# A change to a kernel

A Trainium2 kernel in raw Bass. Each change is traced through the code before it is run; then its result is given, and at the end why.

## The inputs

From the reference program:

~~~python
kernel_name = 'mk_dlrm_tower_d1_rec_r8_59fab8'
~~~

The reference program's inputs, by name, type and shape:

~~~text
dense_ctx: float32 [512, 16]
ids: int32 [512, 39]
tbl_0: float32 [1250, 64]
tbl_1: float32 [12500, 64]
tbl_2: float32 [1250, 64]
tbl_3: float32 [1250, 64]
tbl_4: float32 [1000, 64]
tbl_5: float32 [1000, 64]
tbl_6: float32 [125000, 64]
tbl_7: float32 [12500, 64]
tbl_8: float32 [1250, 64]
tbl_9: float32 [125000, 64]
tbl_10: float32 [1250, 64]
tbl_11: float32 [1000, 64]
tbl_12: float32 [12500, 64]
tbl_13: float32 [1000, 64]
tbl_14: float32 [1000, 64]
tbl_15: float32 [12500, 64]
tbl_16: float32 [1000, 64]
tbl_17: float32 [125000, 64]
tbl_18: float32 [1250, 64]
tbl_19: float32 [1000, 64]
tbl_20: float32 [12500, 64]
tbl_21: float32 [1250, 64]
tbl_22: float32 [1000, 64]
tbl_23: float32 [1250, 64]
tbl_24: float32 [1000, 64]
tbl_25: float32 [1250, 64]
tbl_26: float32 [1000, 64]
tbl_27: float32 [1250, 64]
tbl_28: float32 [1000, 64]
tbl_29: float32 [12500, 64]
tbl_30: float32 [1250, 64]
tbl_31: float32 [1000, 64]
tbl_32: float32 [1250, 64]
tbl_33: float32 [12500, 64]
tbl_34: float32 [1250, 64]
tbl_35: float32 [1250, 64]
tbl_36: float32 [1000, 64]
tbl_37: float32 [1000, 64]
tbl_38: float32 [1000, 64]
W_top1: float32 [757, 512]
b_top1: float32 [512]
W_top2: float32 [512, 256]
b_top2: float32 [256]
W_top3: float32 [256, 1]
~~~

## The kernel

This version passes the check below.

~~~python
from contextlib import ExitStack
import numpy as np
import concourse.bass as bass
from concourse import mybir
P = 128
BATCH, NUM_FIELDS, DIM, DENSE = 512, 39, 64, 16
HIDDEN1, HIDDEN2 = 512, 256
TILES = BATCH // P
SPLIT = 3
SET = 32
BLOCKS = {0: 10, 1: 98, 2: 10, 3: 10, 4: 8, 5: 8, 6: 977, 7: 98, 8: 10, 9: 977, 10: 10, 11: 8, 12: 98,
          13: 8, 14: 8, 15: 98, 16: 8, 17: 977, 18: 10, 19: 8, 20: 98, 21: 10, 22: 8, 23: 10, 24: 8,
          25: 10, 26: 8, 27: 10, 28: 8, 29: 98, 30: 10, 31: 8, 32: 10, 33: 98, 34: 10, 35: 10, 36: 8,
          37: 8, 38: 8}
WIDE, NARROW = 10, 8
SMALL = [f for f in range(NUM_FIELDS) if BLOCKS[f] == NARROW] + [f for f in range(NUM_FIELDS) if BLOCKS[f] == WIDE]
LARGE = [f for f in range(NUM_FIELDS) if BLOCKS[f] > WIDE]
NS, NL = len(SMALL), len(LARGE)
GROUPS = [(0, 5, NARROW), (5, 5, NARROW), (10, 5, NARROW), (15, 4, WIDE), (19, 4, WIDE), (23, 3, WIDE), (26, 3, WIDE)]
FIRST_BLOCK = [sum(n * b for _, n, b in GROUPS[:g]) for g in range(len(GROUPS) + 1)]
ALL_BLOCKS = FIRST_BLOCK[-1]
SET_START = [0, 10, 19, NS]
PLACE = {}
for _i, _f in enumerate(SMALL):
    _s = max(s for s in range(3) if SET_START[s] <= _i)
    PLACE[_f] = SET * _s + SPLIT * (_i - SET_START[_s])
for _i, _f in enumerate(LARGE):
    PLACE[_f] = SET * 3 + SPLIT * _i
CHUNK_PAIRS = [105, 128, 128, 128, 128, 124]
CHUNK_ROWS = [CHUNK_PAIRS[0] + DENSE + 1] + CHUNK_PAIRS[1:]
CHUNKS = len(CHUNK_PAIRS)
def chunks_of_pairs():
    small = {f: n for n, f in enumerate(SMALL)}
    late = [GROUPS[g][0] for g in (3, 4, 5, 6)]
    both_small, one_large = [[] for _ in range(5)], [[] for _ in range(5)]
    for i in range(NUM_FIELDS):
        for j in range(i + 1, NUM_FIELDS):
            stage = sum(max(small.get(i, -1), small.get(j, -1)) >= n for n in late)
            (both_small if i in small and j in small else one_large)[stage].append((i, j))
    middle = both_small[1] + both_small[2]
    queue = (both_small[0] + middle[:128] + one_large[0] + one_large[1] + one_large[2] + middle[128:]
             + both_small[3] + one_large[3] + both_small[4] + one_large[4])
    assert len(queue) == sum(CHUNK_PAIRS) == NUM_FIELDS * (NUM_FIELDS - 1) // 2
    return [queue[sum(CHUNK_PAIRS[:c]):sum(CHUNK_PAIRS[:c + 1])] for c in range(CHUNKS)]
QUADS = -(-NS // 2)
HALF_SUMMED, HALF_WIDTH = (1, 2), 8
ACT_SUMMED = {4: [1], 5: [0]}
STEPS = [((0,), 0, 4), ((2,), 0, 2), ((1,), 0, 4), ((3,), 0, 2), ((2, 3), 2, 3), ((4,), 0, 3), ((5,), 0, 3),
         ((2, 3, 4, 5), 3, 4)]
SELECTOR = {c: 1 + 2 * n for n, c in enumerate(dict.fromkeys(c for chunks, _, _ in STEPS for c in chunks))}
FIRST_SELECTORS = 5
HALVES = 2
TURNS = [(0, 64, 0, 4), (96, 128, 0, 2), (0, 96, 0, 4), (96, 128, 2, 3), (64, 96, 0, 4), (64, 96, 0, 4),
         (96, 128, 3, 4)]
def build(nc, ids, tables, large, consts, selectors, quad_w, w1, w2, dense_t, out):
    fp32, bf16, i32 = mybir.dt.float32, mybir.dt.bfloat16, mybir.dt.int32
    ALU, ACT, AX = mybir.AluOpType, mybir.ActivationFunctionType, mybir.AxisListType
    with ExitStack() as ctx:
        def sb(name, shape, dt):
            return ctx.enter_context(nc.sbuf_tensor(name, shape, dt))
        def sem(name):
            return ctx.enter_context(nc.semaphore(name))
        n_ids = TILES * NS
        ids_sb = sb("ids_sb", [P, TILES * NL + 2 * n_ids], i32)
        gather_ids = ids_sb[:, 0:TILES * NL]
        block_ids = ids_sb[:, TILES * NL:TILES * NL + n_ids]
        flat_ids = ids_sb[:, TILES * NL + n_ids:]
        block_of = sb("block_of", [P, n_ids], i32)
        row_of = sb("row_of", [P, n_ids], i32)
        row_sq = sb("row_sq", [P, n_ids], i32)
        row_sq_digit = sb("row_sq_digit", [P, 2, n_ids], i32)
        digits = sb("digits", [P, 3, n_ids], bf16)
        query = sb("query", [3, NS * BATCH], bf16)
        quad_w_sb = sb("quad_w_sb", [3, P], bf16)
        consts_sb = sb("consts_sb", [P, 1 + WIDE + 4 + P], fp32)
        one_minus_sq = consts_sb[:, 0:1]
        block_iota = consts_sb[:, 1:1 + WIDE]
        b2_sb = consts_sb[:, 1 + WIDE:3 + WIDE]
        w3_sb = consts_sb[:, 3 + WIDE:5 + WIDE]
        ident_f = consts_sb[:, 5 + WIDE:]
        sel_sb = sb("sel_sb", [P, 2 * CHUNKS + 1, P], bf16)
        ident = sel_sb[:, 0, :]
        tables_sb = sb("tables_sb", [P, ALL_BLOCKS, DIM], fp32)
        gathered = sb("gathered", [P, TILES, NL, DIM], fp32)
        row_sums = sb("row_sums", [P, ALL_BLOCKS], fp32)
        row_rest = sb("row_rest", [P, ALL_BLOCKS], fp32)
        row_parts = sb("row_parts", [P, SPLIT * ALL_BLOCKS], bf16)
        large_sums = sb("large_sums", [P, TILES, NL], fp32)
        large_rest = sb("large_rest", [P, TILES, NL], fp32)
        onehot = sb("onehot", [P, NS, BATCH], bf16)
        mask = sb("mask", [P, TILES * ALL_BLOCKS], bf16)
        masked = sb("masked", [P, 2, 512], fp32)
        parts = sb("parts", [P, TILES, P], bf16)
        parts_t = sb("parts_t", [P, BATCH], bf16)
        zeros = sb("zeros", [P, 512], bf16)
        left = sb("left", [P, 2, 512], fp32)
        z = sb("z", [P, CHUNKS, BATCH], fp32)
        w1_sb = sb("w1_sb", [P, CHUNKS, HIDDEN1], fp32)
        w2_sb = sb("w2_sb", [P, HIDDEN1 // P, HIDDEN2], fp32)
        h1 = sb("h1", [P, HIDDEN1 // P, BATCH], fp32)
        h2 = sb("h2", [P, HIDDEN2 // P, BATCH], fp32)
        warm = sb("warm", [P, 1], fp32)
        y = sb("y", [1, BATCH], fp32)
        h1_ps = ctx.enter_context(nc.psum_tensor("h1_ps", [P, HIDDEN1 // P, 512], fp32))
        pair_ps = ctx.enter_context(nc.psum_tensor("pair_ps", [P, 2, 512], fp32))
        look_ps = ctx.enter_context(nc.psum_tensor("look_ps", [P, 512], fp32))
        turn_ps = ctx.enter_context(nc.psum_tensor("turn_ps", [P, 512], fp32))
        turn_bf = turn_ps[:, :].bitcast(bf16)
        def half_ps(g):
            return pair_ps[:, g % 2, 0:2 * GROUPS[g][2] * HALF_WIDTH].rearrange("p (c w) -> p c w", w=HALF_WIDTH)
        def quad_banks(u):
            return h1_ps[:, 2 * (u % 2):2 * (u % 2) + 2, :]
        h2_ps = [look_ps, turn_ps]
        y_ps = h1_ps[0:1, 0:HALVES, 0:BATCH // HALVES]
        ids_loaded = sem("ids_loaded")
        consts_loaded = sem("consts_loaded")
        quad_w_loaded = sem("quad_w_loaded")
        sel_loaded = [sem(f"sel_loaded_{n}") for n in range(2)]
        tables_loaded = [[sem(f"tables_loaded_{g}_{half}") for half in range(2)] for g in range(len(GROUPS))]
        w1_loaded = [sem(f"w1_loaded_{c}") for c in range(CHUNKS)]
        w2_loaded = sem("w2_loaded")
        dense_loaded = sem("dense_loaded")
        query_loaded = sem("query_loaded")
        rows_gathered = [sem(f"rows_gathered_{t}") for t in range(TILES)]
        out_stored = sem("out_stored")
        warmup_ready = sem("warmup_ready")
        zeros_set = sem("zeros_set")
        dve_steps = sem("dve_steps")
        digits_ready = sem("digits_ready")
        quads_ready = sem("quads_ready")
        half_summed = sem("half_summed")
        rows_summed = sem("rows_summed")
        rows_summed_act = sem("rows_summed_act")
        onehots_ready = sem("onehots_ready")
        row_parts_ready = sem("row_parts_ready")
        lookups_ready = sem("lookups_ready")
        lookups_masked = sem("lookups_masked")
        small_parts_ready = sem("small_parts_ready")
        large_parts_ready = sem("large_parts_ready")
        turned = sem("turned")
        parts_t_ready = sem("parts_t_ready")
        pairs_selected = sem("pairs_selected")
        left_copied = sem("left_copied")
        z_ready = sem("z_ready")
        layer1_done = sem("layer1_done")
        h1_ready = [sem(f"h1_ready_{m}") for m in range(HIDDEN1 // P)]
        layer2_done = sem("layer2_done")
        h2_ready = [sem(f"h2_ready_{m}") for m in range(HIDDEN2 // P)]
        layer3_done = sem("layer3_done")
        y_ready = sem("y_ready")
        block = ctx.enter_context(nc.Block())
        @block.sync
        def _(sp):
            sp.dma_start(ids_sb[:, :], ids).then_inc(ids_loaded, 16)
            issued = []
            def load(dst, src, loaded):
                if len(issued) >= 3:
                    sp.wait_ge(issued[-3], 16)
                sp.dma_start(dst, src).then_inc(loaded, 16)
                issued.append(loaded)
            def load_tables(g):
                (_, count, blocks), a = GROUPS[g], FIRST_BLOCK[g]
                middle = a + count // 2 * blocks
                for n, part in enumerate((slice(a, middle), slice(middle, FIRST_BLOCK[g + 1]))):
                    load(tables_sb[:, part, :], tables[:, part, :], tables_loaded[g][n])
            def load_w1(c):
                load(w1_sb[:, c, :], w1[:, c, :], w1_loaded[c])
            load_tables(0)
            sp.wait_ge(digits_ready, 1)
            for k in range(3):
                sp.dma_start(query[k:k + 1, :].rearrange("k (p n) -> k p n", p=P), digits[:, k, :])\
                  .then_inc(query_loaded, 16)
            load_tables(1)
            load_tables(2)
            load_tables(3)
            load(sel_sb[:, 0:FIRST_SELECTORS, :], selectors[:, 0:FIRST_SELECTORS, :], sel_loaded[0])
            load(z[CHUNK_PAIRS[0]:CHUNK_ROWS[0], 0, :], dense_t, dense_loaded)
            load_w1(0)
            load_tables(4)
            load(sel_sb[:, FIRST_SELECTORS:, :], selectors[:, FIRST_SELECTORS:, :], sel_loaded[1])
            load_w1(2)
            load_tables(5)
            load_w1(1)
            load_tables(6)
            for c in range(3, CHUNKS):
                load_w1(c)
            load(w2_sb[:, :, :], w2, w2_loaded)
            sp.wait_ge(y_ready, 2)
            sp.dma_start(out.rearrange("b a -> a b"), y[:, :]).then_inc(out_stored, 16)
            sp.wait_ge(out_stored, 16)
        @block.gpsimd
        def _(pool):
            pool.memset(zeros[:, :], 0.0).then_inc(warmup_ready, 1)
            pool.memset(parts[:, :, :], 0.0).then_inc(zeros_set, 1)
            pool.memset(parts_t[:, :], 0.0).then_inc(zeros_set, 1)
            pool.wait_ge(ids_loaded, 16)
            for t in range(TILES):
                for n in range(NL):
                    k = t * NL + n
                    pool.indirect_dma_start(
                        out=gathered[:, t, n, :], out_offset=None, in_=large[n],
                        in_offset=bass.IndirectOffsetOnAxis(ap=gather_ids[:, k:k + 1], axis=0))\
                        .then_inc(rows_gathered[t], 16)
        @block.scalar
        def _(act):
            act.dma_start(consts_sb[:, :], consts).then_inc(consts_loaded, 16)
            act.dma_start(quad_w_sb[:, :], quad_w).then_inc(quad_w_loaded, 16)
            act.wait_ge(consts_loaded, 16)
            nc.scalar.activation(warm[:, :], one_minus_sq, ACT.Relu)
            def make_onehots(first, end):
                for u in range(first, end):
                    fields = min(2, NS - 2 * u)
                    act.wait_ge(quads_ready, u + 1)
                    nc.scalar.activation(onehot[:, 2 * u:2 * u + fields, :], quad_banks(u)[:, 0:fields, :], ACT.Relu,
                                         bias=one_minus_sq).then_inc(onehots_ready, 1)
            def sum_field_rows(g, f):
                _, count, blocks = GROUPS[g]
                act.wait_ge(tables_loaded[g][f >= count // 2], 16)
                for c in range(FIRST_BLOCK[g] + f * blocks, FIRST_BLOCK[g] + (f + 1) * blocks):
                    last = nc.scalar.activation(tables_sb[:, c, :], tables_sb[:, c, :], ACT.Copy,
                                                accum_out=row_sums[:, c:c + 1])
                last.then_inc(rows_summed_act, 1)
            def copy_turn(n):
                c0, c1, t0, t1 = TURNS[n]
                act.wait_ge(turned, n + 1)
                if n == 0:
                    act.wait_ge(zeros_set, 2)
                nc.scalar.activation(parts_t[c0:c1, t0 * P:t1 * P], turn_bf[c0:c1, t0 * P:t1 * P],
                                     ACT.Copy)\
                  .then_inc(parts_t_ready, 1)
            def copy_left(n):
                chunks, t0, t1 = STEPS[n]
                width = len(chunks) * (t1 - t0) * P
                act.wait_ge(pairs_selected, n + 1)
                if n >= 2:
                    act.wait_ge(z_ready, n - 1)
                nc.scalar.activation(left[:, n % 2, 0:width], pair_ps[:, 0, 0:width], ACT.Copy)\
                  .then_inc(left_copied, 1)
            def relu1(m):
                act.wait_ge(layer1_done, m + 1)
                nc.scalar.activation(h1[:, m, :], h1_ps[:, m, :], ACT.Relu).then_inc(h1_ready[m], 1)
            make_onehots(0, QUADS)
            copy_turn(0)
            copy_left(0)
            sum_field_rows(4, 1)
            copy_turn(1)
            copy_left(1)
            sum_field_rows(5, 0)
            copy_turn(2)
            copy_left(2)
            copy_left(3)
            copy_turn(3)
            copy_left(4)
            copy_turn(4)
            copy_left(5)
            copy_turn(5)
            copy_left(6)
            copy_turn(6)
            copy_left(7)
            relu1(0)
            relu1(2)
            act.wait_ge(layer2_done, 1)
            nc.scalar.activation(h2[:, 0, :], h2_ps[0][:, :], ACT.Relu, bias=b2_sb[:, 0:1]).then_inc(h2_ready[0], 1)
            act.wait_ge(layer3_done, 1)
            nc.scalar.activation(y[:, 0:BATCH // HALVES], y_ps[:, 0, :], ACT.Copy).then_inc(y_ready, 1)
        @block.tensor
        def _(pe):
            def quads(first, end, between=lambda u: keep_warm(2)):
                for u in range(first, end):
                    if u >= 2:
                        pe.wait_ge(onehots_ready, u - 1)
                    for f in range(2 * u, min(2 * u + 2, NS)):
                        last = nc.tensor.matmul(quad_banks(u)[:, f % 2, :], quad_w_sb[:, :],
                                                query[:, f * BATCH:(f + 1) * BATCH], start=True, stop=True)
                    last.then_inc(quads_ready, 1)
                    between(u)
            def half_sum(g, part):
                b = FIRST_BLOCK[g + 1]
                a = b - 2 * GROUPS[g][2]
                products = DIM // HALF_WIDTH
                if part == 0:
                    pe.wait_ge(tables_loaded[g][0], 16)
                    pe.wait_ge(tables_loaded[g][1], 16)
                for k in range(part * products // 2, (part + 1) * products // 2):
                    last = nc.tensor.matmul(half_ps(g), ident_f,
                                            tables_sb[:, a:b, k * HALF_WIDTH:(k + 1) * HALF_WIDTH],
                                            start=(k == 0), stop=(k == products - 1))
                if part == 1:
                    last.then_inc(half_summed, 1)
            def keep_warm(n, bank=turn_ps):
                for _ in range(n):
                    nc.tensor.matmul(bank[:, :], zeros[:, 0:P], zeros[:, :], start=True, stop=True)
            def lookups(g):
                first, count, blocks = GROUPS[g]
                n = SPLIT * blocks
                pe.wait_ge(row_parts_ready, g + 1)
                pe.wait_ge(onehots_ready, (first + count + 1) // 2)
                if g >= 1:
                    pe.wait_ge(lookups_masked, g)
                for t in range(TILES):
                    for f in range(count):
                        at = (t * count + f) * n
                        src = SPLIT * FIRST_BLOCK[g] + f * n
                        last = nc.tensor.matmul(look_ps[:, at:at + n], onehot[:, first + f, t * P:(t + 1) * P],
                                                row_parts[:, src:src + n], start=True, stop=True)
                last.then_inc(lookups_ready, 1)
            def turn(n):
                c0, c1, t0, t1 = TURNS[n]
                for t in range(t0, t1):
                    last = nc.tensor.transpose(turn_bf[c0:c1, t * P:(t + 1) * P], parts[:, t, c0:c1], ident)
                last.then_inc(turned, 1)
            def select(n):
                chunks, t0, t1 = STEPS[n]
                w = (t1 - t0) * P
                rows = {0: 64, 2: 96}.get(n, P)
                if n >= 1:
                    pe.wait_ge(z_ready, n)
                for side in range(2):
                    for i, c in enumerate(chunks):
                        last = nc.tensor.matmul(pair_ps[:, side, i * w:(i + 1) * w], sel_sb[0:rows, SELECTOR[c] + side, :],
                                                parts_t[0:rows, t0 * P:t1 * P], start=True, stop=True)
                last.then_inc(pairs_selected, 1)
            def layer1(n, between=lambda i: None):
                chunks, t0, t1 = STEPS[n]
                last_step = n == len(STEPS) - 1
                pe.wait_ge(z_ready, n + 1)
                for c in chunks:
                    pe.wait_ge(w1_loaded[c], 16)
                order = [(c, m) for c in chunks for m in range(HIDDEN1 // P)]
                if last_step:
                    order.sort(key=lambda cm: cm[1])
                for i, (c, m) in enumerate(order):
                    rows = CHUNK_ROWS[c]
                    last = nc.tensor.matmul(h1_ps[:, m, t0 * P:t1 * P], w1_sb[0:rows, c, m * P:(m + 1) * P],
                                            z[0:rows, c, t0 * P:t1 * P], start=(n == 0), stop=(c == CHUNKS - 1),
                                            skip_group_check=True)
                    if last_step and c == CHUNKS - 1:
                        last.then_inc(layer1_done, 1)
                    between(i)
            def layer2():
                for k in range(HIDDEN1 // P):
                    pe.wait_ge(h1_ready[k], 1)
                    for m in range(HIDDEN2 // P):
                        last = nc.tensor.matmul(h2_ps[m][:, :], w2_sb[:, k, m * P:(m + 1) * P], h1[:, k, :],
                                                start=(k == 0), stop=(k == HIDDEN1 // P - 1))
                        if k == HIDDEN1 // P - 1:
                            last.then_inc(layer2_done, 1)
            def layer3():
                width = BATCH // HALVES
                for k in range(HIDDEN2 // P):
                    pe.wait_ge(h2_ready[k], 1)
                    for half in range(HALVES):
                        last = nc.tensor.matmul(y_ps[:, half, :], w3_sb[:, k:k + 1],
                                                h2[:, k, half * width:(half + 1) * width],
                                                start=(k == 0), stop=(k == HIDDEN2 // P - 1))
                        if k == HIDDEN2 // P - 1:
                            last.then_inc(layer3_done, 1)
            pe.wait_ge(warmup_ready, 1)
            keep_warm(20)
            pe.wait_ge(quad_w_loaded, 16)
            pe.wait_ge(query_loaded, 3 * 16)
            quads(0, 4)
            lookups(0)
            quads(4, 6, lambda u: half_sum(1, u - 4))
            quads(6, 8)
            lookups(1)
            quads(8, 10, lambda u: half_sum(2, u - 8))
            quads(10, 12)
            lookups(2)
            quads(12, QUADS)
            pe.wait_ge(sel_loaded[0], 16)
            pe.wait_ge(small_parts_ready, 3)
            turn(0)
            lookups(3)
            pe.wait_ge(rows_summed, 2)
            pe.wait_ge(parts_t_ready, 1)
            select(0)
            pe.wait_ge(onehots_ready, QUADS)
            keep_warm(3, h1_ps[:, 3, :])
            pe.wait_ge(dense_loaded, 16)
            def pairs_of_early_tiles(i):
                if i == 1:
                    pe.wait_ge(large_parts_ready, 2)
                    turn(1)
                if i == 2:
                    pe.wait_ge(parts_t_ready, 2)
                    select(1)
            layer1(0, pairs_of_early_tiles)
            layer1(1, lambda i: i == 0 and lookups(4))
            pe.wait_ge(small_parts_ready, 5)
            turn(2)
            keep_warm(3, pair_ps[:, 0, :])
            pe.wait_ge(parts_t_ready, 3)
            pe.wait_ge(sel_loaded[1], 16)
            select(2)
            keep_warm(5)
            select(3)
            layer1(2, lambda i: (i == 1 and lookups(5), i == 2 and (pe.wait_ge(large_parts_ready, 3), turn(3))))
            pe.wait_ge(parts_t_ready, 4)
            select(4)
            layer1(3, lambda i: (i == 1 and (pe.wait_ge(small_parts_ready, 6), turn(4)), i == 2 and lookups(6)))
            pe.wait_ge(parts_t_ready, 5)
            select(5)
            layer1(4, lambda i: i == 1 and (pe.wait_ge(small_parts_ready, 7), turn(5)))
            pe.wait_ge(parts_t_ready, 6)
            select(6)
            layer1(5, lambda i: i == 1 and (pe.wait_ge(large_parts_ready, 4), turn(6)))
            pe.wait_ge(parts_t_ready, 7)
            select(7)
            layer1(6)
            layer1(7)
            pe.wait_ge(w2_loaded, 16)
            layer2()
            layer3()
        @block.vector
        def _(dve):
            chain = [0]
            def link(instruction):
                chain[0] += 1
                instruction.then_inc(dve_steps, 1)
                dve.wait_ge(dve_steps, chain[0])
            def split(total, rest, hi, mid, lo, done, between=(lambda: None, lambda: None)):
                nc.vector.tensor_copy(hi, total).then_inc(dve_steps, 1)
                chain[0] += 1
                after_hi = chain[0]
                between[0]()
                dve.wait_ge(dve_steps, after_hi)
                nc.vector.tensor_tensor(rest, total, hi, ALU.subtract).then_inc(dve_steps, 1)
                chain[0] += 1
                after_rest = chain[0]
                between[1]()
                dve.wait_ge(dve_steps, after_rest)
                link(nc.vector.tensor_copy(mid, rest))
                nc.vector.tensor_tensor(lo, rest, mid, ALU.subtract).then_inc(done, 1)
            def sum_rows(g, half):
                _, count, blocks = GROUPS[g]
                mine = [f for f in ((range(count // 2), range(count // 2, count))[half])
                        if f not in ACT_SUMMED.get(g, []) and not (g in HALF_SUMMED and f >= count - 2)]
                first, end = FIRST_BLOCK[g] + mine[0] * blocks, FIRST_BLOCK[g] + (mine[-1] + 1) * blocks
                dve.wait_ge(tables_loaded[g][half], 16)
                nc.vector.tensor_reduce(row_sums[:, first:end], tables_sb[:, first:end, :], op=ALU.add, axis=AX.X)\
                  .then_inc(dve_steps, 1)
                chain[0] += 1
            def sum_halves(g):
                b = FIRST_BLOCK[g + 1]
                dve.wait_ge(half_summed, g)
                nc.vector.tensor_reduce(row_sums[:, b - 2 * GROUPS[g][2]:b], half_ps(g), op=ALU.add, axis=AX.X)\
                  .then_inc(rows_summed, 1)
                dve.wait_ge(rows_summed, g)
            def split_rows(g, between=(lambda: None, lambda: None)):
                _, count, blocks = GROUPS[g]
                a, b = FIRST_BLOCK[g], FIRST_BLOCK[g + 1]
                dve.wait_ge(dve_steps, chain[0])
                if g in ACT_SUMMED:
                    dve.wait_ge(rows_summed_act, sum(len(fs) for h, fs in ACT_SUMMED.items() if h <= g))
                by_part = row_parts[:, SPLIT * a:SPLIT * b].rearrange("p (f s c) -> p f s c", s=SPLIT, c=blocks)
                split(row_sums[:, a:b].rearrange("p (f c) -> p f c", c=blocks),
                      row_rest[:, a:b].rearrange("p (f c) -> p f c", c=blocks),
                      by_part[:, :, 0, :], by_part[:, :, 1, :], by_part[:, :, 2, :], row_parts_ready, between)
            def keep_block(g):
                _, count, blocks = GROUPS[g]
                n = TILES * count
                keep = mask[:, TILES * FIRST_BLOCK[g]:TILES * FIRST_BLOCK[g + 1]].rearrange("p (n c) -> p n c", c=blocks)
                dve.wait_ge(lookups_ready, g + 1)
                nc.vector.tensor_tensor(
                    masked[:, g % 2, 0:n * SPLIT * blocks].rearrange("p (n s c) -> p n s c", s=SPLIT, c=blocks),
                    look_ps[:, 0:n * SPLIT * blocks].rearrange("p (n s c) -> p n s c", s=SPLIT, c=blocks),
                    keep.unsqueeze(2).to_broadcast([P, n, SPLIT, blocks]), ALU.mult).then_inc(lookups_masked, 1)
            def sum_blocks(g):
                first, count, blocks = GROUPS[g]
                place = PLACE[SMALL[first]]
                dve.wait_ge(lookups_masked, g + 1)
                if g in (3, 5, 6):
                    dve.wait_ge(turned, {3: 1, 5: 3, 6: 5}[g])
                with nc.allow_low_precision(reason="a sum of one bfloat16 value and zeros is exact"):
                    nc.vector.tensor_reduce(
                        parts[:, :, place:place + SPLIT * count],
                        masked[:, g % 2, 0:TILES * count * SPLIT * blocks]
                        .rearrange("p (t m c) -> p t m c", t=TILES, c=blocks),
                        op=ALU.add, axis=AX.X).then_inc(small_parts_ready, 1)
            def large_parts(t):
                dve.wait_ge(rows_gathered[t], NL * 16)
                link(nc.vector.tensor_reduce(large_sums[:, t, :], gathered[:, t, :, :], op=ALU.add, axis=AX.X))
                by_part = parts[:, t, 3 * SET:3 * SET + SPLIT * NL].rearrange("p (f s) -> p f s", s=SPLIT)
                split(large_sums[:, t, :], large_rest[:, t, :], by_part[:, :, 0], by_part[:, :, 1], by_part[:, :, 2],
                      large_parts_ready)
            def multiply_pairs(n):
                chunks, t0, t1 = STEPS[n]
                w = (t1 - t0) * P
                rows = min(CHUNK_PAIRS[c] for c in chunks) if len(chunks) == 1 else P
                cols = slice(0, len(chunks) * w)
                dve.wait_ge(left_copied, n + 1)
                nc.vector.tensor_tensor(
                    z[0:rows, chunks[0]:chunks[0] + len(chunks), t0 * P:t1 * P],
                    pair_ps[0:rows, 1, cols].rearrange("p (c w) -> p c w", w=w),
                    left[0:rows, n % 2, cols].rearrange("p (c w) -> p c w", w=w), ALU.mult).then_inc(z_ready, 1)
            def relu1(m):
                dve.wait_ge(layer1_done, m + 1)
                nc.vector.tensor_scalar(h1[:, m, :], h1_ps[:, m, :], 0.0, None, ALU.max).then_inc(h1_ready[m], 1)
            dve.wait_ge(ids_loaded, 16)
            link(nc.vector.tensor_scalar(row_of[:, :], flat_ids, P - 1, None, ALU.bitwise_and))
            nc.vector.tensor_copy(digits[:, 2, :], row_of[:, :])
            link(nc.vector.tensor_tensor(row_sq[:, :], row_of[:, :], row_of[:, :], ALU.mult))
            nc.vector.tensor_scalar(row_sq_digit[:, 0, :], row_sq[:, :], 7, None, ALU.logical_shift_right)
            link(nc.vector.tensor_scalar(row_sq_digit[:, 1, :], row_sq[:, :], P - 1, None, ALU.bitwise_and))
            nc.vector.tensor_copy(digits[:, 0:2, :], row_sq_digit[:, :, :]).then_inc(digits_ready, 1)
            link(nc.vector.tensor_scalar(block_of[:, :], block_ids, 7, None, ALU.logical_shift_right))
            dve.wait_ge(consts_loaded, 16)
            for g0, g1 in ((0, 3), (3, len(GROUPS))):
                a, b, blocks = GROUPS[g0][0], GROUPS[g1 - 1][0] + GROUPS[g1 - 1][1], GROUPS[g0][2]
                n = TILES * (b - a)
                at = TILES * FIRST_BLOCK[g0]
                link(nc.vector.tensor_tensor(
                    mask[:, at:at + n * blocks].rearrange("p (n c) -> p n c", c=blocks),
                    block_of[:, TILES * a:TILES * b].unsqueeze(2).to_broadcast([P, n, blocks]),
                    block_iota[:, 0:blocks].unsqueeze(1).to_broadcast([P, n, blocks]), ALU.is_equal))
            dve.wait_ge(zeros_set, 2)
            sum_rows(0, 0)
            sum_rows(0, 1)
            split_rows(0)
            sum_rows(1, 0)
            sum_rows(1, 1)
            keep_block(0)
            sum_blocks(0)
            sum_rows(2, 0)
            sum_halves(1)
            split_rows(1)
            sum_rows(2, 1)
            keep_block(1)
            sum_blocks(1)
            sum_rows(3, 0)
            sum_halves(2)
            split_rows(2)
            sum_rows(3, 1)
            keep_block(2)
            sum_blocks(2)
            split_rows(3)
            large_parts(0)
            keep_block(3)
            sum_blocks(3)
            multiply_pairs(0)
            large_parts(1)
            sum_rows(4, 0)
            sum_rows(4, 1)
            split_rows(4, (lambda: multiply_pairs(1), lambda: None))
            keep_block(4)
            sum_blocks(4)
            sum_rows(5, 1)
            split_rows(5)
            multiply_pairs(2)
            large_parts(2)
            sum_rows(6, 0)
            multiply_pairs(3)
            sum_rows(6, 1)
            split_rows(6, (lambda: keep_block(5), lambda: sum_blocks(5)))
            multiply_pairs(4)
            keep_block(6)
            sum_blocks(6)
            multiply_pairs(5)
            large_parts(3)
            multiply_pairs(6)
            multiply_pairs(7)
            relu1(1)
            relu1(3)
            dve.wait_ge(layer2_done, 2)
            nc.vector.tensor_scalar(h2[:, 1, :], h2_ps[1][:, :], b2_sb[:, 1:2], 0.0, ALU.add, ALU.max)\
              .then_inc(h2_ready[1], 1)
            dve.wait_ge(layer3_done, 2)
            nc.vector.tensor_copy(y[:, BATCH // HALVES:], y_ps[:, 1, :]).then_inc(y_ready, 1)
def kernel(**inputs):
    import ml_dtypes
    import concourse.bacc as bacc
    from concourse.bass_utils import run_bass_kernel_spmd
    a = {k: np.asarray(v) for k, v in inputs.items()}
    for f in range(NUM_FIELDS):
        assert -(-a[f"tbl_{f}"].shape[0] // P) == BLOCKS[f]
    ids = a["ids"]
    by_tile = ids.reshape(TILES, P, NUM_FIELDS).transpose(1, 0, 2)
    ids_all = np.concatenate(
        [by_tile[:, :, LARGE].reshape(P, -1)]
        + [by_tile[:, :, SMALL[s:s + n]].reshape(P, -1) for s, n, _ in GROUPS]
        + [np.ascontiguousarray(ids[:, SMALL].T).reshape(P, -1)], axis=1)
    def blocked(f):
        rows = a[f"tbl_{f}"]
        padded = np.zeros((BLOCKS[f] * P, DIM), rows.dtype)
        padded[:rows.shape[0]] = rows
        return padded.reshape(BLOCKS[f], P, DIM).transpose(1, 0, 2)
    tables = np.concatenate([blocked(f) for f in SMALL], axis=1)
    chunks = chunks_of_pairs()
    number = {}
    for i in range(NUM_FIELDS):
        for j in range(i + 1, NUM_FIELDS):
            number[i, j] = len(number)
    w1 = np.zeros((P, CHUNKS, HIDDEN1), np.float32)
    selectors = np.zeros((P, 2 * CHUNKS + 1, P), ml_dtypes.bfloat16)
    for c, pairs in enumerate(chunks):
        w1[:len(pairs), c] = a["W_top1"][[number[p] for p in pairs]]
        for r, pair in enumerate(pairs):
            for side in range(2):
                selectors[PLACE[pair[side]]:PLACE[pair[side]] + SPLIT, SELECTOR[c] + side, r] = 1
    selectors[:, 0] = np.eye(P)
    w1[CHUNK_PAIRS[0]:CHUNK_ROWS[0] - 1, 0] = a["W_top1"][len(number):]
    w1[CHUNK_ROWS[0] - 1, 0] = a["b_top1"]
    dense_t = np.concatenate([a["dense_ctx"].T, np.ones((1, BATCH), np.float32)])
    w2 = a["W_top2"].reshape(HIDDEN1 // P, P, HIDDEN2).transpose(1, 0, 2)
    q = np.arange(P)
    consts = np.concatenate([(1 - q * q)[:, None], np.tile(np.arange(WIDE), (P, 1)),
                             a["b_top2"].reshape(-1, P).T, a["W_top3"].reshape(-1, P).T, np.eye(P)],
                            axis=1).astype(np.float32)
    quad_w = np.stack([np.full(P, -128), np.full(P, -1), 2 * q]).astype(ml_dtypes.bfloat16)
    arrays = {"ids": ids_all, "tables": tables}
    arrays.update({f"large_{f}": a[f"tbl_{f}"] for f in LARGE})
    arrays.update(consts=consts, selectors=selectors, quad_w=quad_w, w1=w1, w2=w2, dense_t=dense_t)
    arrays = {k: np.ascontiguousarray(v) for k, v in arrays.items()}
    nc = bacc.Bacc("TRN2", target_bir_lowering=False, num_devices=1)
    ap = {k: nc.dram_tensor(k, v.shape, mybir.dt.from_np(v.dtype), kind="ExternalInput").ap()
          for k, v in arrays.items()}
    out = nc.dram_tensor("out", (BATCH, 1), mybir.dt.float32, kind="ExternalOutput").ap()
    build(nc, ap["ids"], ap["tables"], [ap[f"large_{f}"] for f in LARGE], ap["consts"], ap["selectors"],
          ap["quad_w"], ap["w1"], ap["w2"], ap["dense_t"], out)
    result = run_bass_kernel_spmd(nc, [arrays], core_ids=[0])
    return result.results[0]["out"]
~~~

## The check

Each version is built for the chip and then run in the instruction-level simulator with its race detector on. The run must end, and the outputs must be finite and agree with the reference within bounds. A version can fail by a data race, a semaphore race, a deadlock, NaN or inf, wrong values, a read of memory that it has not written, or a refusal by the build. The simulator fills memory that was never written with NaN and refuses most reads of bytes that still belong to an earlier tile. The race detector takes semaphore waits and drains, with what follows from them, as order. Queue order serves between TensorE's matmuls and transposes, except in the row-tile case below; on another engine it does not order a compute instruction's write after an earlier compute instruction's read, whatever the distance. It also counts as data races, when nothing orders them, two engines on one PSUM bank and 32-partition quadrant, reads included; two matmuls from different row tiles of one tiling mode into one bank and quadrant; and two Pool instructions in which different Q7 cores both read or both write the same 16 partitions, the cores being counted from each operand's start partition. A wait on an engine's compute instruction covers its earlier compute instructions. Most reads of SBUF or PSUM bytes last written under another tensor's name are refused, padding included.

## Change 1, to the kernel above

~~~diff
--- before.py
+++ after.py
@@ -43,8 +43,8 @@
     assert len(queue) == sum(CHUNK_PAIRS) == NUM_FIELDS * (NUM_FIELDS - 1) // 2
     return [queue[sum(CHUNK_PAIRS[:c]):sum(CHUNK_PAIRS[:c + 1])] for c in range(CHUNKS)]
 QUADS = -(-NS // 2)
-HALF_SUMMED, HALF_WIDTH = (1, 2), 8
-ACT_SUMMED = {4: [1], 5: [0]}
+HALF_SUMMED, HALF_WIDTH = {1: (3, 5), 2: (3, 5), 3: (2, 4), 4: (0, 2)}, 8
+ACT_SUMMED = {4: [3], 5: [0]}
 STEPS = [((0,), 0, 4), ((2,), 0, 2), ((1,), 0, 4), ((3,), 0, 2), ((2, 3), 2, 3), ((4,), 0, 3), ((5,), 0, 3),
          ((2, 3, 4, 5), 3, 4)]
 SELECTOR = {c: 1 + 2 * n for n, c in enumerate(dict.fromkeys(c for chunks, _, _ in STEPS for c in chunks))}
@@ -106,8 +106,11 @@
         look_ps = ctx.enter_context(nc.psum_tensor("look_ps", [P, 512], fp32))
         turn_ps = ctx.enter_context(nc.psum_tensor("turn_ps", [P, 512], fp32))
         turn_bf = turn_ps[:, :].bitcast(bf16)
+        def half_blocks(g):
+            return [FIRST_BLOCK[g] + f * GROUPS[g][2] for f in HALF_SUMMED[g]]
         def half_ps(g):
-            return pair_ps[:, g % 2, 0:2 * GROUPS[g][2] * HALF_WIDTH].rearrange("p (c w) -> p c w", w=HALF_WIDTH)
+            bank = h1_ps[:, 3, :] if g == 4 else pair_ps[:, g % 2, :]
+            return bank[:, 0:2 * GROUPS[g][2] * HALF_WIDTH].rearrange("p (c w) -> p c w", w=HALF_WIDTH)
         def quad_banks(u):
             return h1_ps[:, 2 * (u % 2):2 * (u % 2) + 2, :]
         h2_ps = [look_ps, turn_ps]
@@ -274,18 +277,20 @@
                                                 query[:, f * BATCH:(f + 1) * BATCH], start=True, stop=True)
                     last.then_inc(quads_ready, 1)
                     between(u)
-            def half_sum(g, part):
-                b = FIRST_BLOCK[g + 1]
-                a = b - 2 * GROUPS[g][2]
+            def half_sum(g, part=0, of=1):
+                a, b = half_blocks(g)
                 products = DIM // HALF_WIDTH
                 if part == 0:
-                    pe.wait_ge(tables_loaded[g][0], 16)
-                    pe.wait_ge(tables_loaded[g][1], 16)
-                for k in range(part * products // 2, (part + 1) * products // 2):
+                    for half in range(2):
+                        if half == (HALF_SUMMED[g][0] >= GROUPS[g][1] // 2):
+                            pe.wait_ge(tables_loaded[g][half], 16)
+                    if g == 3:
+                        pe.wait_ge(rows_summed, 1)
+                for k in range(part * products // of, (part + 1) * products // of):
                     last = nc.tensor.matmul(half_ps(g), ident_f,
                                             tables_sb[:, a:b, k * HALF_WIDTH:(k + 1) * HALF_WIDTH],
                                             start=(k == 0), stop=(k == products - 1))
-                if part == 1:
+                if part == of - 1:
                     last.then_inc(half_summed, 1)
             def keep_warm(n, bank=turn_ps):
                 for _ in range(n):
@@ -361,22 +366,23 @@
             pe.wait_ge(query_loaded, 3 * 16)
             quads(0, 4)
             lookups(0)
-            quads(4, 6, lambda u: half_sum(1, u - 4))
+            quads(4, 6, lambda u: half_sum(1, u - 4, 2))
             quads(6, 8)
             lookups(1)
-            quads(8, 10, lambda u: half_sum(2, u - 8))
-            quads(10, 12)
+            quads(8, 10, lambda u: half_sum(2, u - 8, 2))
+            quads(10, 12, lambda u: half_sum(3, u - 10, 4))
             lookups(2)
-            quads(12, QUADS)
+            quads(12, 14, lambda u: half_sum(3, u - 10, 4))
+            quads(14, QUADS)
             pe.wait_ge(sel_loaded[0], 16)
             pe.wait_ge(small_parts_ready, 3)
             turn(0)
             lookups(3)
-            pe.wait_ge(rows_summed, 2)
+            pe.wait_ge(rows_summed, 3)
             pe.wait_ge(parts_t_ready, 1)
             select(0)
             pe.wait_ge(onehots_ready, QUADS)
-            keep_warm(3, h1_ps[:, 3, :])
+            half_sum(4)
             pe.wait_ge(dense_loaded, 16)
             def pairs_of_early_tiles(i):
                 if i == 1:
@@ -385,6 +391,7 @@
                 if i == 2:
                     pe.wait_ge(parts_t_ready, 2)
                     select(1)
+                    pe.wait_ge(rows_summed, 4)
             layer1(0, pairs_of_early_tiles)
             layer1(1, lambda i: i == 0 and lookups(4))
             pe.wait_ge(small_parts_ready, 5)
@@ -435,16 +442,16 @@
             def sum_rows(g, half):
                 _, count, blocks = GROUPS[g]
                 mine = [f for f in ((range(count // 2), range(count // 2, count))[half])
-                        if f not in ACT_SUMMED.get(g, []) and not (g in HALF_SUMMED and f >= count - 2)]
+                        if f not in ACT_SUMMED.get(g, []) and f not in range(*HALF_SUMMED.get(g, (0, 0)))]
                 first, end = FIRST_BLOCK[g] + mine[0] * blocks, FIRST_BLOCK[g] + (mine[-1] + 1) * blocks
                 dve.wait_ge(tables_loaded[g][half], 16)
                 nc.vector.tensor_reduce(row_sums[:, first:end], tables_sb[:, first:end, :], op=ALU.add, axis=AX.X)\
                   .then_inc(dve_steps, 1)
                 chain[0] += 1
             def sum_halves(g):
-                b = FIRST_BLOCK[g + 1]
+                a, b = half_blocks(g)
                 dve.wait_ge(half_summed, g)
-                nc.vector.tensor_reduce(row_sums[:, b - 2 * GROUPS[g][2]:b], half_ps(g), op=ALU.add, axis=AX.X)\
+                nc.vector.tensor_reduce(row_sums[:, a:b], half_ps(g), op=ALU.add, axis=AX.X)\
                   .then_inc(rows_summed, 1)
                 dve.wait_ge(rows_summed, g)
             def split_rows(g, between=(lambda: None, lambda: None)):
@@ -531,16 +538,16 @@
             sum_rows(3, 0)
             sum_halves(2)
             split_rows(2)
-            sum_rows(3, 1)
             keep_block(2)
             sum_blocks(2)
+            sum_halves(3)
             split_rows(3)
             large_parts(0)
             keep_block(3)
             sum_blocks(3)
             multiply_pairs(0)
             large_parts(1)
-            sum_rows(4, 0)
+            sum_halves(4)
             sum_rows(4, 1)
             split_rows(4, (lambda: multiply_pairs(1), lambda: None))
             keep_block(4)
~~~

### Trace

1. Hunks in order.
 - Constants: `HALF_SUMMED` becomes a dict, {1:(3,5), 2:(3,5), 3:(2,4), 4:(0,2)}; `ACT_SUMMED` goes from `{4: [1], 5: [0]}` to `{4: [3], 5: [0]}`.
 - `half_blocks`/`half_ps`: block range from the dict; g=4 uses `h1_ps[:, 3, :]`, the others `pair_ps[:, g % 2]`.
 - `half_sum(g, part, of)`: one wait on `tables_loaded[g][half]`, plus `rows_summed` 1 for g=3; increments `half_summed` on the last part.
 - PE program: half_sum(3) in four parts over quads 10..13; `rows_summed` 3 before select(0); `half_sum(4)` replaces a keep_warm.
 - `pairs_of_early_tiles`: `rows_summed` 4 at i == 2.
 - DVE: `sum_rows` filter, `sum_halves` range; sum_rows(3,1) and sum_rows(4,0) become sum_halves(3) and sum_halves(4).

2. Ranges. Groups 1 and 2 have 5 fields of 8 blocks, so (3,5) is the old last two fields and `b` equals FIRST_BLOCK[g+1]. Group 3 has 4 fields of 10 blocks: fields 2 and 3. Group 4: fields 0 and 1. Columns are 2*10*8 = 160 fp32 at most, within one 512-column bank. The rearrange and the fp32 operands have the same form for all groups. This closes.

3. Does half_sum wait for the right load? `HALF_SUMMED[g][0] >= GROUPS[g][1] // 2`: for g=1, 2, 3 it is 3>=2, 3>=2, 2>=2, so half 1, which holds fields 2 and up. For g=4 it is 0>=2, false, so half 0, fields 0 and 1. Each waits for exactly the half it reads. Closed by `pe.wait_ge(tables_loaded[g][half], 16)`.

4. Parts of group 3: `half_sum(3, u - 10, 4)` at u=10, 11, 12, 13 gives parts 0..3, k ranges 0-2, 2-4, 4-6, 6-8. start at k=0, stop at k=7, the increment at part 3. Bank 1 of `pair_ps` last served group 1. Can PE overwrite it while DVE still reads? `pe.wait_ge(rows_summed, 1)` follows sum_halves(1)'s reduce; closed. Group 2 uses bank 0, so its read may still be running without a bank meeting.

5. Deadlock in that region? At u=10 PE waits for sum_halves(1). DVE reaches it after keep_block(0) and sum_rows(2,0), needing lookups(0) and half_summed 1, both issued earlier on PE. lookups(2) needs split_rows(2), which needs sum_halves(2), half_summed 2 at u=9. sum_halves(3) needs u=13, after lookups(2), and DVE does keep_block(2) and sum_blocks(2) first, needing only lookups(2). lookups(3) then needs split_rows(3) after sum_halves(3). No cycle.

6. select(0) writes both `pair_ps` banks. `rows_summed` 3 covers the reads of banks 0 and 1 by sum_halves(2) and sum_halves(3), since DVE increments in that order. Closed.

7. half_sum(4) writes h1_ps bank 3. Its last reader is ACT's one-hot activation; `pe.wait_ge(onehots_ready, QUADS)` precedes. The next writer is layer1(0) with m=3: `between(2)` runs after the m=2 matmul and waits `rows_summed` 4, so the sum_halves(4) read is finished. DVE needs multiply_pairs(0), large_parts(1) and half_summed 4, none of which depends on m=3. turn(1) at i=1 needs large_parts_ready 2, before sum_halves(4) on DVE. No cycle and no bank conflict.

8. Who now writes `row_sums` of each group-4 field? DVE sum_halves(4): fields 0 and 1. DVE sum_rows(4,1): range(2,4) without 3, so field 2. Field 3 is left to ACT by `ACT_SUMMED = {4: [3], ...}`. The ACT program is not in the diff and still says `sum_field_rows(4, 1)`. That function takes f as an argument and never consults ACT_SUMMED, so ACT sums field 1, not field 3.

9. First consequence: what orders ACT's field-1 work against the PE? The call runs
`nc.scalar.activation(tables_sb[:, c, :], tables_sb[:, c, :], ACT.Copy, accum_out=row_sums[:, c:c + 1])`
for c = FIRST_BLOCK[4]+10 .. +19, writing `tables_sb` in place. half_sum(4) on PE reads `tables_sb[:, a:b, ...]` with a = FIRST_BLOCK[4], b = a+20, which includes those ten blocks. ACT comes to it after copy_left(0), that is after `pairs_selected` 1, and waits `tables_loaded[4][0]`. PE issues half_sum(4) after select(0), waiting `onehots_ready` QUADS and the same load. Does either wait for the other? ACT signals `rows_summed_act`, which PE never waits on; PE signals `half_summed`, which ACT never waits on. ACT's in-place write and the PE's read are therefore unordered, though the values written back are the same. The architecture page of the Trainium skill states that engines run in parallel and synchronize only through semaphores.

10. Second consequence: sum_halves(4) on DVE writes `row_sums` for blocks FIRST_BLOCK[4]..+19, and ACT's accum_out writes +10..+19. DVE's wait on `rows_summed_act` comes only in split_rows(4), after sum_halves(4) has issued. ACT waits on nothing from it. This is a second unordered pair, write against write.

11. Third consequence: field 3's blocks, +30..+39, are never written in `row_sums`. split_rows(4) reads `row_sums[:, a:b]` over all 40 blocks, so it meets NaN-filled memory. Is that earlier than the race? The read needs `rows_summed_act` 1, which is ACT's ten activations, and it follows sum_halves(4), which waits half_summed 4. Both racing sides are done before the unwritten read begins. The counts match, so nothing hangs: `sum(len(fs) ...)` is 1 for g=4 and ACT gives 1.

12. Remaining places: sum_rows(5,1) and sum_field_rows(5,0) are unchanged and agree. sum_halves's own wait keeps its results visible to split_rows. Group 3's DVE sum over fields 0 and 1 is covered by the dve_steps wait in split_rows(3).

13. Weighing: the buffer and bank moves hold, but the ACT call disagrees with the new table. It yields an unordered tables_sb write against the PE read, an unordered row_sums double write, and then an unwritten field-3 sum read. Both racing pairs come before the unwritten read on every schedule, so the forecast is a data race first, with the unwritten read (and NaN after it) behind.

Verdict before the run: it fails with a data race (chance of passing: 3 in 100).

### Result

The version read memory that it had not written, or went out of bounds.

~~~text
RuntimeError: Attempt to read data for sbuf tensor row_sums (id: 18) accessed memory that's partially uninitialized
~~~

## Trying a fix

Steps 8 and 11 already found this fault. The message's `row_sums` is read by `split_rows(4)` over columns 160 to 199, of which 190 to 199 are unwritten. Passing field 3 to the printed ACT call supplies them and removes the overlaps of steps 9 and 10.

~~~diff
--- before.py
+++ after.py
@@ -246,5 +246,5 @@
             copy_turn(0)
             copy_left(0)
-            sum_field_rows(4, 1)
+            sum_field_rows(4, 3)
             copy_turn(1)
             copy_left(1)
~~~

The three writers of group 4 now cover disjoint fields: 0 and 1 by `sum_halves(4)`, 2 by `sum_rows(4, 1)`, 3 by ACT. ACT then waits for `tables_loaded[4][1]`, whose load depends on no later compute, so no cycle appears. The `rows_summed_act` counts stay 1 and 2. PE no longer reads blocks that ACT rewrites. What remains is a race or precision fault hidden behind the stopped run, which looks unlikely. Chance of passing: 93 in 100.

The patched version passed the check.

The pass confirms that giving ACT field 3 cures the refused read; the patched version was not run on a chip. The patch adds no wait, and all four PE half sums and the group 4 reassignment stay. The race detector passes the patched order, but no run shows that the overlaps of steps 9 and 10 would have been reported. The code shows no other call to mend.

## Why change 1 failed

The deciding rule, that a read of bytes never written is refused, is in the check's text. Before the change, `sum_rows(4, 0)` wrote field 0, ACT wrote field 1 and `sum_rows(4, 1)` wrote fields 2 and 3, so every column had one writer. A chip would be harmed too (not run): by the code, whatever lay in the unwritten columns would enter field 3's lookups.

The trace in hindsight. Steps 8 and 11 reached the cause. Step 13 went wrong in its forecast: it ranked the race first because "Both racing pairs come before the unwritten read", assuming without a check that two accesses earlier in execution are also reported earlier. The run ended on the refused read instead.

The printed code already showed that read to be certain: the ACT count is met and no instruction writes those columns on any schedule.

The unordered pairs of steps 9 and 10 do stand in the failing code, though no run shows them reported. The patched version has neither, because field 3 is outside the blocks that `half_sum(4)` reads and `sum_halves(4)` writes. The original kernel was protected because DVE and PE there left field 1 of group 4 to ACT alone.

To carry over. When a table that divides work among engines is edited, check each engine's hard-coded call against it and list the writer of every column; a completion count that still matches does not show that the right piece was written.
